# A change to a kernel

A Trainium2 kernel in raw Bass. Each change is traced through the code before it is run; then its result is given, and at the end why.

## The inputs

From the reference program:

~~~python
kernel_name = 'mk_sandwich_d1_jaxref_r4_6e304d'
~~~

The reference program's inputs, by name, type and shape:

~~~text
L0_attn_x: float32 [8, 1024, 256]
L0_attn_norm_w: float32 [256]
L0_attn_in_proj_w: float32 [256, 1024]
L0_attn_conv_w: float32 [512, 1, 4]
L0_attn_conv_b: float32 [512]
L0_attn_A_log: float32 [512, 16]
L0_attn_D: float32 [512]
L0_attn_x_proj_w: float32 [512, 33]
L0_attn_dt_proj_w: float32 [1, 512]
L0_attn_dt_proj_b: float32 [512]
L0_attn_out_proj_w: float32 [512, 256]
L0_ffn_gate_weight: float32 [16, 256]
L0_ffn_e_bias: float32 [16]
L0_ffn_gate_proj: float32 [16, 128, 256]
L0_ffn_up_proj: float32 [16, 128, 256]
L0_ffn_down_proj: float32 [16, 256, 128]
~~~

## The kernel

This version passes the check below. Parts that the changes do not touch are left out, as marked.

~~~python
from contextlib import ExitStack
import numpy as np
import concourse.bass as bass
from concourse import mybir
F32 = mybir.dt.float32
I32 = mybir.dt.int32
ALU = mybir.AluOpType
ACT = mybir.ActivationFunctionType
AX = mybir.AxisListType
P = 128
BATCH, SEQ, DM = (8, 1024, 256)
DI, NS, TAPS = (512, 16, 4)
NE, NG, DE, TOPK, TOPG = (16, 4, 128, 4, 2)
CH = 512
TB = CH // P
KM = DM // P
MT = DI // P
HALVES = SEQ // CH
NC = BATCH * HALVES
SG = 4
CB = P // SG
NSIG = NS // SG
NBETA = P // CB
GPC = MT * NSIG
NGRP = NC * GPC
HIST = TAPS - 1
NH, NTH, NWD = (3, 4, 4)
DVE_CONV = (0, 1)
PE_CONV = (2, 3)
MOFF = 10
LATE2 = GPC - MOFF
# ... lines 32 to 34 left out
assert NSIG == 4 and NBETA == 4 and MT == 4 and NE == GPC and KM == 2 and TB == 4
# ... lines 36 to 39 left out
FREED_BY = dict(xT0='xT0', xT1='xT1', b0='tap0', b1='tap1', b2='raw2', b3='raw3', k2='tap2', k3='tap3', z0='z0', z1='z1', z2='z2', z3='z3', xp='xd', db='dt', r0='rev0', r1='rev1', x0='x2T0', x1='x2T1', rt='ex', ct='cmT')
# ... lines 41 to 58 left out
    def __init__(self, sem, names, first=None):
        self.sem, self.names, self.per, self.first = (sem, names, len(names), first or names)
        assert len(set(names)) == len(names) and set(names) == set(self.first)
    def at(self, c, name):
        return c * self.per + (self.names if c else self.first).index(name) + 1
def sandwich_kernel(nc, x, w_in, w_out, w_gu, w_dn, w_x, w_rt, cols, alog, ebias, consts, sel_dt, out):
    with ExitStack() as ctx:
        def sb(name, shape, dt=F32):
            return ctx.enter_context(nc.sbuf_tensor(name, shape, dt))
        def pb(name):
            return ctx.enter_context(nc.psum_tensor(name, [P, 512], F32))
        def sem(name):
            return ctx.enter_context(nc.semaphore(name))
        def scratch(name, shape):
            return nc.dram_tensor(name, shape, F32, kind='Internal').ap()
        dt_d = scratch('dt_d', (NC * DI, CH))
        dx_d = scratch('dx_d', (NC * DI, CH))
        bc_d = scratch('bc_d', (NC * 2 * NS, CH))
# ... lines 77 to 84 stand in the diff
        Wdn = sb('Wdn', [P, NWD, DM])
        Wx = sb('Wx', [P, MT, 2 * NS + 1])
# ... lines 87 to 96 stand in the diff
        norm_w = Cols[:, MT * (TAPS + 4):MT * (TAPS + 4) + KM]
        ident = Cst[:, 0:P]
# ... lines 99 to 105 stand in the diff
        rn = flat[:, 0:TB * DM].rearrange('p (b h) -> p b h', b=TB)
        xT = sb('xT', [P, KM, CH])
        R = flat[:, 0:8 * TB * NE].rearrange('p (k e) -> p k e', k=8)
        my = sb('my', [P, TB, DM])[:, :, :]
        xd_cm = sb('xd_cm', [64 + NE, CH])
        xd, cmT = (xd_cm[0:2 * NS + 1, :], xd_cm[64:64 + NE, :])
        XB = sb('XB', [P, MT, HIST + CH])
        dt = XB[:, :, HIST:HIST + CH]
        XC = sb('XC', [P, 2, MT, CH])
        SZ = sb('SZ', [P, 2, MT, CH])
# ... lines 116 to 122 left out
        dtr = sb('dtr', [P, 2, NBETA, CH])
        dxr = sb('dxr', [P, 2, NBETA, CH])
        Bb = sb('Bb', [P, NSIG, CH])
        Cb = sb('Cb', [P, NSIG, CH])
        hs = sb('hs', [P, NH, NBETA, CH])
        carry = sb('carry', [P, GPC * NBETA])
        x1 = sb('x1', [P, 2, TB, DM])
        x2T = sb('x2T', [P, 2, KM, CH])
# ... lines 131 to 137 left out
        th = sb('th', [P, NTH, CH])
        cmb = sb('cmb', [P, 2, CH])
# ... lines 140 to 143 left out
        Y, Gp, Up, FP = (pb('Y'), pb('Gp'), pb('Up'), pb('FP'))
        MY = [pb('MY0'), pb('MY1')]
        banks = [FP, Gp, Up, MY[0], MY[1]]
        n_dve = Steps(sem('n_dve'), rsqrt_names('r') + ['nb'])
        e_act = Steps(sem('e_act'), ['sum', 'nm', 'sq', 'var', 'xr'])
        f_act = Steps(sem('f_act'), ['xT0', 'xT1', 'raw0', 'tap0', 'raw1', 'tap1', 'raw2', 'tap2', 'raw3', 'tap3', 'z0', 'silu_x', 'xd', 'dt', 'z1', 'z2', 'z3'],
            ['xT0', 'xT1', 'raw0', 'tap0', 'raw1', 'tap1', 'raw2', 'raw3', 'tap2', 'tap3', 'silu_x', 'z0', 'xd', 'dt', 'z1', 'z2', 'z3'])
        s_gate = sem('s_gate')
# ... lines 152 to 157 stand in the diff
        m_g, m_u, m_d, m_th, m_v, m_w, m_a = (sem(k) for k in ('m_g', 'm_u', 'm_d', 'm_th', 'm_v', 'm_w', 'm_a'))
        z_act = Steps(sem('z_act'), ['my', 'nm', 'sq', 'var', 'zn'])
        z_dve = Steps(sem('z_dve'), rsqrt_names('r') + ['nb'])
        ld_w, ld_w2, w_act, w_dve = (sem(k) for k in ('ld_w', 'ld_w2', 'w_act', 'w_dve'))
        ld_xin = sem('ld_xin')
        ld_x = [sem(f'ld_x{k}') for k in range(2)]
        ld_dt = [sem(f'ld_dt{k}') for k in range(2)]
        ld_dx = [sem(f'ld_dx{k}') for k in range(4)]
        ld_B = [sem(f'ld_B{s}') for s in range(NSIG)]
        ld_C = [sem(f'ld_C{s}') for s in range(NSIG)]
        ld_cm = [sem(f'ld_cm{k}') for k in range(2)]
        ld_wd = [sem(f'ld_wd{k}') for k in range(NWD)]
        st_dt, st_dx, st_xd, st_cm = (sem(k) for k in ('st_dt', 'st_dx', 'st_xd', 'st_cm'))
        st_out = [sem(f'st_out{k}') for k in range(2)]
        dt_0, dx_0, st_dt0, st_dx0 = (sem(k) for k in ('dt_0', 'dx_0', 'st_dt0', 'st_dx0'))
        x1_sum, out_sum, z_add = (sem(k) for k in ('x1_sum', 'out_sum', 'z_add'))
        block = ctx.enter_context(nc.Block())
        early = [(Cst, consts), (Cols, cols), (Win, w_in), (A, alog), (Wx, w_x), (SelDt, sel_dt)]
        late = [(Wout, w_out), (Wrt, w_rt), (Ebias, ebias), (Wgu, w_gu)]
# ... lines 177 to 180 left out
        slots = {GPC + MOFF + q: [q] for q in range(NC * NE)}
        last = GPC * (NC - 1) + MOFF
        for G in range(last, last + NE):
# ... lines 184 to 188 left out
        def groups():
            for p in range(-2, NC + 2):
                for g in range(GPC):
                    yield (p, g, p * GPC + g)
        @block.sync
        def _(sp):
            def load_weights(lot, done):
                for t, src in lot:
                    sp.dma_start(t[tuple((slice(None) for _ in src.shape))], src).then_inc(done, 16)
            def load_xin(c):
                if c > 0:
                    sp.wait_ge(fp_full, filled(c - 3, 'xT1'))
# ... lines 201 to 222 stand in the diff
                sp.dma_start(dxr[:, M % 2, 2 * k:2 * k + 2, :].rearrange('p b t -> p (b t)'), src.unsqueeze(1).broadcast_to([CB, SG, 2 * CH])).then_inc(ld_dx[2 * (M % 2) + k], 16)
            def load_B(c, s):
                if s == 0:
                    sp.wait_ge(st_xd, 16 * (c + 1))
                if c > 0:
                    sp.wait_ge(s_u, c * GPC - NSIG + s + 1)
                src = bc_d.rearrange('(c k s g) t -> c k s g t', c=NC, k=2, s=NSIG)[c, 0, s]
                sp.dma_start(Bb[:, s, :], src.unsqueeze(0).broadcast_to([CB, SG, CH])).then_inc(ld_B[s], 16)
            def load_C(c, s):
                if c > 0:
                    sp.wait_ge(s_c, c * GPC - NSIG + s + 1)
                src = bc_d.rearrange('(c k s g) t -> c k s g t', c=NC, k=2, s=NSIG)[c, 1, s]
                sp.dma_start(Cb[:, s, :], src.unsqueeze(0).broadcast_to([CB, SG, CH])).then_inc(ld_C[s], 16)
# ... lines 236 to 238 left out
                if q >= 2:
                    sp.wait_ge(m_a, q - 1)
                sp.dma_start(cmb[:, q % 2, :], cm_d[q].partition_broadcast(P)).then_inc(ld_cm[q % 2], 16)
            def load_wd(q):
                if q >= NWD:
                    sp.wait_ge(m_d, q - NWD + 1)
                sp.dma_start(Wdn[:, q % NWD, :], w_dn[:, q % NE, :]).then_inc(ld_wd[q % NWD], 16)
            def first_part():
# ... lines 247 to 255 stand in the diff
                load_dt(0)
                load_B(0, 1)
                load_C(0, 0)
# ... lines 259 to 267 stand in the diff
            load_xin(0)
            load_weights(early, ld_w)
            for p, g, G in groups():
                c = p + 1
                for q in experts_at(G - 1):
                    load_cm(q)
                for q in experts_at(G):
                    load_wd(q)
                if p == -1 and g == 8:
                    first_part()
                if in_f(p) and p >= 0:
                    if g == 8:
                        sp.wait_ge(f_act.sem, f_act.at(c, 'xd'))
# ... lines 281 to 290 stand in the diff
                if 0 <= p < NC:
                    M = p * MT
                    if g in (4, 8):
                        load_dt(M + g // NSIG + 1)
                        load_dx(M + g // NSIG + 1, 0)
                        load_dx(M + g // NSIG + 1, 1)
                    if g in (0, 1):
                        load_C(p, g + 2)
# ... lines 299 to 323 left out
                    load_dt(p * MT + 1)
                    load_dx(p * MT + 1, 0)
                    load_dx(p * MT + 1, 1)
                if p == 0 and g == 2:
                    load_weights(late, ld_w2)
            for k in range(2):
                sp.wait_ge(st_out[k], 16 * (NC // 2))
            sp.wait_ge(out_sum, 16 * (NC - 1))
        @block.tensor
        def _(pe):
            pe.wait_ge(ld_w, 16 * len(early))
            def bank_free(p, f):
                k = max((n for n in range(FILL_NO[p, f]) if bank_no(*FILL_AT[n]) == bank_no(p, f)), default=None)
                if k is not None:
                    p0, f0 = FILL_AT[k]
                    if f0 in P_FILLS:
                        pe.wait_ge(p_act.sem, p_act.at(p0 - 1, FREED_BY[f0]))
                    else:
                        pe.wait_ge(f_act.sem, f_act.at(p0 + (2 if f0 in E_FILLS else 1), FREED_BY[f0]))
            def e_turn(p, q):
                c = p + 2
                bank_free(p, f'xT{q}')
                if q == 0:
                    pe.wait_ge(e_act.sem, e_act.at(c, 'xr'))
                for b in range(TB):
                    mm = pe.transpose(bank(p, f'xT{q}')[:, b * P:(b + 1) * P], xin[:, b, q * P:(q + 1) * P], ident)
                mm.then_inc(fp_full, 1)
            def f_in(p, f):
                c = p + (2 if f in E_FILLS else 1)
                bank_free(p, f)
                if f == 'b0':
                    pe.wait_ge(f_act.sem, f_act.at(c, 'xT1'))
                    if c == 0:
                        pe.wait_ge(w_dve, 1)
                c0 = (int(f[1]) + (MT if f[0] == 'z' else 0)) * P
                for q in range(KM):
                    mm = pe.matmul(bank(p, f)[:, :], Win[:, q, c0:c0 + P], xT[:, q, :], start=q == 0, stop=q == KM - 1)
                mm.then_inc(fp_full, 1)
            def f_conv(p, m):
                c = p + 1
                bank_free(p, f'k{m}')
                pe.wait_ge(f_act.sem, f_act.at(c, f'raw{m}'))
                if m == PE_CONV[0] and c > 0:
                    pe.wait_ge(f_dve.sem, f_dve.at(c - 1, 'hist'))
                if m == PE_CONV[0] and c == 0:
                    pe.wait_ge(w_dve, 2)
                for k in range(TAPS):
                    mm = pe.matmul(bank(p, f'k{m}')[:, :], Kdiag[:, PE_CONV.index(m) * TAPS + k, :], XB[:, m, k:k + CH], start=k == 0, stop=k == TAPS - 1)
                mm.then_inc(fp_full, 1)
            def f_x(p):
                c = p + 1
                bank_free(p, 'xp')
                pe.wait_ge(f_act.sem, f_act.at(c, 'silu_x'))
                for m in range(MT):
                    mm = pe.matmul(bank(p, 'xp')[0:2 * NS + 1, :], Wx[:, m, :], XC[:, c % 2, m, :], start=m == 0, stop=m == MT - 1)
                mm.then_inc(fp_full, 1)
            def f_dt(p):
                c = p + 1
                bank_free(p, 'db')
                pe.wait_ge(f_act.sem, f_act.at(c, 'xd'))
                pe.matmul(bank(p, 'db')[:, :], SelDt[:, :], xd[:, :], start=True, stop=True).then_inc(fp_full, 1)
            def p_out(p, k):
                c = p - 1
                bank_free(p, f'r{k}')
                if k == 0:
                    pe.wait_ge(p_act.sem, p_act.at(c, 'xn1'))
                    pe.wait_ge(y_gate, (c + 1) * MT)
                for b in (2 * k, 2 * k + 1):
                    o = FP[:, (b % 2) * DM:(b % 2 + 1) * DM]
                    for m in range(MT):
                        pe.matmul(o, SZ[:, c % 2, m, b * P:(b + 1) * P], Wout[:, m, :], start=m == 0, stop=False)
                    mm = pe.matmul(o, ident, rn[:, b, :], start=False, stop=True)
                mm.then_inc(fp_full, 1)
            def p_turn(p, q):
# ... lines 398 to 401 left out
                for b in range(TB):
                    mm = pe.transpose(FP[:, b * P:(b + 1) * P], rn[:, b, q * P:(q + 1) * P], ident)
                mm.then_inc(fp_full, 1)
            def p_route(p):
# ... lines 406 to 408 left out
                for b in range(TB):
                    for q in range(KM):
                        mm = pe.matmul(FP[:, b * NE:(b + 1) * NE], x2T[:, c % 2, q, b * P:(b + 1) * P], Wrt[:, q, :], start=q == 0, stop=q == KM - 1)
                mm.then_inc(fp_full, 1)
            def p_comb(p):
# ... lines 414 to 416 left out
                for b in range(TB):
                    mm = pe.transpose(FP[0:NE, b * P:(b + 1) * P], comb[:, b * NE:(b + 1) * NE], ident)
                mm.then_inc(fp_full, 1)
            def gate(q):
                c, e = divmod(q, NE)
# ... lines 422 to 425 left out
                for k in range(KM):
                    mm = pe.matmul(Gp[:, :], Wgu[:, k, e, 0:DE], x2T[:, c % 2, k, :], start=k == 0, stop=k == KM - 1)
                mm.then_inc(m_g, 1)
            def up(q):
                c, e = divmod(q, NE)
                if q >= 1:
                    pe.wait_ge(m_w, q)
                for k in range(KM):
                    mm = pe.matmul(Up[:, :], Wgu[:, k, e, DE:2 * DE], x2T[:, c % 2, k, :], start=k == 0, stop=k == KM - 1)
                mm.then_inc(m_u, 1)
            def down(q):
                c, e = divmod(q, NE)
                pe.wait_ge(m_a, q + 1)
                pe.wait_ge(ld_wd[q % NWD], 16 * (q // NWD + 1))
                if e == 0 and c > 0:
                    pe.wait_ge(z_act.sem, z_act.at(c - 1, 'my'))
                for b in range(TB):
                    mm = pe.matmul(MY[b // 2][:, (b % 2) * DM:(b % 2 + 1) * DM], th[:, q % NTH, b * P:(b + 1) * P], Wdn[:, q % NWD, :], start=e == 0 and b % 2 == 0, stop=e == NE - 1 and b % 2 == 1)
                mm.then_inc(m_d, 1)
# ... lines 445 to 459 stand in the diff
                e_turn(-2, 1)
                f_in(-2, 'b0')
                f_in(-2, 'b1')
                f_in(-1, 'b2')
                f_in(-1, 'b3')
                f_conv(-1, 2)
                f_conv(-1, 3)
                f_in(-1, 'z0')
                f_x(-1)
# ... lines 469 to 474 stand in the diff
                f_in(-1, 'b1')
            first_part()
            for p, g, G in groups():
                if p < 0:
                    continue
                F, R_ = (in_f(p), in_p(p))
                now = experts_at(G)
                if p == 1 and g == 2:
                    pe.wait_ge(ld_w2, 16 * len(late))
                if 0 <= G - 2 < NGRP:
                    add_states(G - 2)
                if now:
                    gate(now[0])
                    up(now[0])
# ... lines 489 to 516 left out
                if len(now) == 2:
                    gate(now[1])
                    up(now[1])
        @block.scalar
        def _(act):
            def decay(h):
                G, beta = divmod(h, NBETA)
                M = G // NSIG
                if h % (NSIG * NBETA) == 0:
                    act.wait_ge(ld_dt[M % 2], 16 * (M // 2 + 1))
                if h >= 2:
                    act.wait_ge(s_h, h - 1)
                k = h % (GPC * NBETA)
                act.activation(dA[h % 2][:, :], dtr[:, M % 2, beta, :], ACT.Exp, scale=A[:, k:k + 1]).then_inc(s_dA, 1)
            def tanh(q):
# ... lines 532 to 534 left out
                act.activation(th[:, q % NTH, :], Gp[:, :], ACT.Tanh, scale=0.5).then_inc(m_th, 1)
# ... lines 536 to 539 left out
            def variance(v, sq):
                return act.activation(v, sq, ACT.Copy, scale=1.0 / DM, bias=LN_EPS)
            dx_half = [flat[:, (TB + b) * DM:(TB + b + 1) * DM] for b in range(TB)]
            xb_half = [XB[:, b // 2, HIST + b % 2 * DM:HIST + (b % 2 + 1) * DM] for b in range(TB)]
            def e_sums(c):
                act.wait_ge(ld_xin, 16 * (c + 1))
                for b in range(TB):
                    ins = act.activation(xin[:, b, :], xin[:, b, :], ACT.Copy, accum_out=e_s[:, b:b + 1])
# ... lines 548 to 554 stand in the diff
                squares(xin, n_sq[:, 0:TB], n_nm[:, c % 4, TB:2 * TB], dx_half).then_inc(e_act.sem, 1)
                act.wait_ge(e_act.sem, e_act.at(c, 'sq'))
                act.activation(n_v[:, 0:TB], n_sq[:, 0:TB], ACT.Copy, scale=(1.0 + RMS_EPS) / DM, bias=LN_EPS * RMS_EPS)
                variance(n_v[:, TB:2 * TB], n_sq[:, 0:TB]).then_inc(e_act.sem, 1)
            def e_norm(c):
                act.wait_ge(n_dve.sem, n_dve.at(c, 'nb'))
                for b in range(TB):
                    ins = act.activation(xin[:, b, :], xin[:, b, :], ACT.Identity, scale=n_rs[:, c % 4, b:b + 1], bias=n_nb[:, c % 4, b:b + 1])
                ins.then_inc(e_act.sem, 1)
            def e_xT(p, q):
                act.wait_ge(fp_full, filled(p, f'xT{q}'))
                act.activation(xT[:, q, :], bank(p, f'xT{q}')[:, :], ACT.Copy).then_inc(f_act.sem, 1)
            def f_b(p, m):
                c = p + (2 if m in DVE_CONV else 1)
# ... lines 569 to 575 stand in the diff
                        act.wait_ge(s_y, (c - 2) * GPC + m * NSIG + 1)
                    act.activation(XC[:, c % 2, m, :], bank(p, f'b{m}')[:, :], ACT.Identity, scale=conv_w[:, m, HIST:HIST + 1], bias=conv_b[:, m:m + 1]).then_inc(f_act.sem, 1)
            def f_tap(p, m):
                c = p + 1
                act.wait_ge(fp_full, filled(p, f'k{m}'))
                if c >= 2:
                    act.wait_ge(s_y, (c - 2) * GPC + m * NSIG + 1)
                act.activation(XC[:, c % 2, m, :], bank(p, f'k{m}')[:, :], ACT.Identity, bias=conv_b[:, m:m + 1]).then_inc(f_act.sem, 1)
            def f_z(p, m):
                c = p + 1
                act.wait_ge(fp_full, filled(p, f'z{m}'))
                act.activation(SZ[:, c % 2, m, :], bank(p, f'z{m}')[:, :], ACT.Copy).then_inc(f_act.sem, 1)
            def f_silu(p):
                c = p + 1
                act.wait_ge(f_dve.sem, f_dve.at(c, f'c{HIST - 1}{DVE_CONV[-1]}'))
                act.wait_ge(f_act.sem, f_act.at(c, f'tap{PE_CONV[-1]}'))
                act.activation(XC[:, c % 2, :, :], XC[:, c % 2, :, :], ACT.Silu).then_inc(f_act.sem, 1)
            def f_silu_z(p):
                c = p + 1
                act.wait_ge(f_act.sem, f_act.at(c, 'z3'))
                act.activation(SZ[:, c % 2, :, :], SZ[:, c % 2, :, :], ACT.Silu).then_inc(s_gate, 1)
            def f_xd(p):
# ... lines 598 to 600 left out
                    act.wait_ge(st_xd, 16 * c)
                act.activation(xd[:, :], bank(p, 'xp')[0:2 * NS + 1, :], ACT.Copy).then_inc(f_act.sem, 1)
            def f_softplus(p):
                c = p + 1
                act.wait_ge(fp_full, filled(p, 'db'))
                act.wait_ge(f_dve.sem, f_dve.at(c, 'hist'))
                for m in range(MT):
                    ins = act.activation(dt[:, m, :], bank(p, 'db')[:, :], ACT.Softplus, scale=dt_w[:, m:m + 1], bias=dt_b[:, m:m + 1])
# ... lines 609 to 614 stand in the diff
                act.activation(carry[:, k:k + NBETA], hs[:, G % NH, :, CH - 1], ACT.Copy).then_inc(s_keep, 1)
            def p_xn(p, k):
                c = p - 1
# ... lines 618 to 624 stand in the diff
            def p_rev(p, k):
                act.wait_ge(fp_full, filled(p, f'r{k}'))
                for b in (2 * k, 2 * k + 1):
                    ins = act.activation(rn[:, b, :], FP[:, b % 2 * DM:(b % 2 + 1) * DM], ACT.Copy, accum_out=p_s[:, b:b + 1])
                ins.then_inc(p_act.sem, 1)
            def p_squares(p, k):
                c = p - 1
                act.wait_ge(p_act.sem, p_act.at(c, f'rev{k}'))
                nm = n_nm[:, (p + 2) % 4, 2 * TB:3 * TB]
                act.activation(nm[:, 2 * k:2 * k + 2], p_s[:, 2 * k:2 * k + 2], ACT.Copy, scale=-1.0 / DM).then_inc(p_act.sem, 1)
# ... lines 635 to 647 left out
            def p_ro(p):
                c = p - 1
                act.wait_ge(n_dve.sem, n_dve.at(p + 2, 'nb'))
                for b in range(TB):
                    ins = act.activation(rn[:, b, :], rn[:, b, :], ACT.Identity, scale=n_rs[:, (p + 2) % 4, 2 * TB + b:2 * TB + b + 1], bias=n_nb[:, (p + 2) % 4, 2 * TB + b:2 * TB + b + 1])
                ins.then_inc(p_act.sem, 1)
            def p_x2(p):
                c = p - 1
                act.wait_ge(p_dve.sem, p_dve.at(c, 'Bnb'))
                for b in range(TB):
                    ins = act.activation(rn[:, b, :], x1[:, c % 2, b, :], ACT.Identity, scale=p_w[:, 1, b:b + 1], bias=p_nb[:, b:b + 1])
# ... lines 659 to 665 left out
            def p_sig(p):
                c = p - 1
                act.wait_ge(fp_full, filled(p, 'rt'))
                act.activation(R[:, 0, :], FP[:, 0:TB * NE], ACT.Exp, scale=-1.0).then_inc(p_act.sem, 1)
                act.wait_ge(p_act.sem, p_act.at(c, 'ex'))
                act.activation(R[:, 0, :], R[:, 0, :], ACT.Copy, bias=1.0).then_inc(p_act.sem, 1)
            def p_comb(p):
# ... lines 673 to 676 left out
                for b in range(TB):
                    ins = act.activation(comb[:, b * NE:(b + 1) * NE], picked[:, b, 0:NE], ACT.Copy, scale=R[:, 7, 2 * TB + b:2 * TB + b + 1])
                ins.then_inc(p_act.sem, 1)
            def p_cmT(p):
# ... lines 681 to 683 left out
                act.activation(cmT[:, :], FP[0:NE, :], ACT.Copy, scale=0.5).then_inc(p_act.sem, 1)
            def z_my(c):
                p = c + 2
                act.wait_ge(m_d, (c + 1) * NE)
                if c > 0:
                    act.wait_ge(out_sum, 16 * c)
                for b in range(TB):
                    ins = act.activation(my[:, b, :], MY[b // 2][:, b % 2 * DM:(b % 2 + 1) * DM], ACT.Copy, accum_out=z_s[:, 0, b:b + 1])
# ... lines 692 to 701 stand in the diff
                act.activation(nm, z_s[:, 0, :], ACT.Copy, scale=-1.0 / DM).then_inc(z_act.sem, 1)
                act.wait_ge(z_act.sem, z_act.at(c, 'nm'))
                squares(my, sq, nm, waste).then_inc(z_act.sem, 1)
                act.wait_ge(z_act.sem, z_act.at(c, 'sq'))
                variance(v, sq).then_inc(z_act.sem, 1)
            def z_norm(c):
                if c < NC - 2:
                    act.wait_ge(n_dve.sem, n_dve.at(c + 5, 'nb'))
# ... lines 710 to 713 left out
                for b in range(TB):
                    ins = act.activation(my[:, b, :], my[:, b, :], ACT.Identity, scale=rs[:, b:b + 1], bias=nb[:, b:b + 1])
                ins.then_inc(z_act.sem, 1)
            def first_part():
# ... lines 718 to 742 left out
                act.wait_ge(w_dve, 3)
# ... lines 744 to 748 left out
            for p, g, G in groups():
# ... lines 750 to 752 left out
                if 0 <= p < NC:
                    decay(G * NBETA + 2)
                    decay(G * NBETA + 3)
# ... lines 756 to 777 left out
                if g == 5 and 0 <= p - 3 < NC - 2:
                    z_norm(p - 3)
                if g == 12 and NC - 2 <= p - 2 < NC:
                    z_squares(p - 2)
                if 0 <= G + 1 < NGRP:
                    decay((G + 1) * NBETA)
                    decay((G + 1) * NBETA + 1)
                if experts_at(G):
# ... lines 786 to 791 stand in the diff
                if F and g in (0, 4):
                    f_b(p, 2 + g // 4)
                if F and g == 1:
                    f_tap(p, PE_CONV[0])
                if R_ and g in (0, 1):
                    p_xn(p, g)
                if 0 <= p + 2 < NC and g == 2:
                    e_sums(p + 2)
# ... lines 800 to 808 left out
                    f_silu(p)
                if F and g == 7:
                    f_xd(p)
                if R_ and g == 8:
                    p_x2T(p, 1)
                if in_e(p) and g == 8:
                    e_norm(p + 2)
                if F and g == 9:
# ... lines 817 to 822 stand in the diff
                    f_z(p, 2)
                if g == 11 and 0 <= p - 2 < NC:
                    z_my(p - 2)
                if g == 12 and NC - 2 <= p - 2 < NC:
                    z_norm(p - 2)
                if in_e(p) and g == 12:
                    e_xT(p, 0)
                if F and g == 13:
# ... lines 831 to 834 left out
        def _(pool):
            def weigh(q):
                pool.wait_ge(m_w, q + 1)
                pool.wait_ge(ld_cm[q % 2], 16 * (q // 2 + 1))
                pool.tensor_tensor(th[:, q % NTH, :], th[:, q % NTH, :], cmb[:, q % 2, :], ALU.mult).then_inc(m_a, 1)
# ... lines 840 to 843 left out
            def read_out(G):
                c, m, s = (G // GPC, G // NSIG % MT, G % NSIG)
                if m == 0:
                    pool.wait_ge(ld_C[s], 16 * (c + 1))
                if c % HALVES < HALVES - 1:
                    pool.wait_ge(s_keep, c // HALVES * GPC + G % GPC + 1)
                else:
                    pool.wait_ge(s_h, (G + 1) * NBETA)
                pool.tensor_tensor(hs[:, G % NH, :, :], hs[:, G % NH, :, :], Cb[:, s, :].unsqueeze(1).broadcast_to([P, NBETA, CH]), ALU.mult).then_inc(s_c, 1)
            for p, g, G in groups():
# ... lines 854 to 857 left out
                if 0 <= G < NGRP:
                    pool.wait_ge(s_u, G + 1)
                for q in experts_at(G - 2):
                    weigh(q)
                if 0 <= G - 1 < NGRP:
                    read_out(G - 1)
        @block.vector
        def _(dve):
            def prepare():
                dve.wait_ge(ld_w, 16 * len(early))
# ... lines 868 to 875 stand in the diff
                dve.memset(picked[:, :, NE:], 1e-20)
                dve.memset(XB[:, :, 0:HIST], 0.0).then_inc(w_dve, 1)
                dve.wait_ge(w_act, 1)
                dve.tensor_scalar(A[:, :], A[:, :], -1.0, None, ALU.mult).then_inc(w_dve, 1)
                dve.wait_ge(w_dve, 3)
            def newton(steps, c, tag, v, y, a):
                def done(name):
                    dve.wait_ge(steps.sem, steps.at(c, f'{tag}_{name}'))
                dve.tensor_scalar(y.bitcast(I32), v.bitcast(I32), -0.5, RSQRT_MAGIC, ALU.mult, ALU.add).then_inc(steps.sem, 1)
                done('guess')
                dve.scalar_tensor_tensor(out=a, in0=y, scalar=-RSQRT_K, in1=y, op0=ALU.mult, op1=ALU.mult).then_inc(steps.sem, 1)
                done('a0')
                dve.tensor_tensor(a, a, v, ALU.mult).then_inc(steps.sem, 1)
                done('t0')
                dve.scalar_tensor_tensor(out=a, in0=a, scalar=1.25 / RSQRT_K, in1=a, op0=ALU.add, op1=ALU.mult).then_inc(steps.sem, 1)
                done('q0')
                dve.scalar_tensor_tensor(out=y, in0=a, scalar=1.875, in1=y, op0=ALU.add, op1=ALU.mult).then_inc(steps.sem, 1)
                done('y0')
                dve.scalar_tensor_tensor(out=a, in0=y, scalar=-0.5, in1=y, op0=ALU.mult, op1=ALU.mult).then_inc(steps.sem, 1)
                done('a1')
                dve.tensor_tensor(a, a, v, ALU.mult).then_inc(steps.sem, 1)
                done('t1')
                dve.scalar_tensor_tensor(out=y, in0=a, scalar=1.5, in1=y, op0=ALU.add, op1=ALU.mult).then_inc(steps.sem, 1)
                done('y1')
            def norms(p):
# ... lines 901 to 910 left out
                dve.tensor_tensor(n_nb[:, i % 4, c0:c1], n_nm[:, i % 4, c0:c1], n_rs[:, i % 4, c0:c1], ALU.mult).then_inc(n_dve.sem, 1)
            def conv(p, m):
                c = p + 1
                dve.wait_ge(f_act.sem, f_act.at(c, f'tap{m}'))
                if m == DVE_CONV[0] and c > 0:
                    dve.wait_ge(f_dve.sem, f_dve.at(c - 1, 'hist'))
                xc = XC[:, c % 2, m, :]
                for k in range(HIST):
                    if k > 0:
                        dve.wait_ge(f_dve.sem, f_dve.at(c, f'c{k - 1}{m}'))
                    dve.scalar_tensor_tensor(out=xc, in0=XB[:, m, k:k + CH], scalar=conv_w[:, m, k:k + 1], in1=xc, op0=ALU.mult, op1=ALU.add).then_inc(f_dve.sem, 1)
            def keep_history(p):
# ... lines 923 to 925 left out
                if c % HALVES < HALVES - 1:
                    dve.tensor_scalar(XB[:, :, 0:HIST], XB[:, :, CH:CH + HIST], 1.0, None, ALU.mult).then_inc(f_dve.sem, 1)
                else:
                    dve.memset(XB[:, :, 0:HIST], 0.0).then_inc(f_dve.sem, 1)
            def f_dx(p):
                c = p + 1
                if c == 0:
                    dve.wait_ge(dt_0, 1)
                    dve.tensor_tensor(DX[:, 0, :], dt[:, 0, :], XC[:, 0, 0, :], ALU.mult).then_inc(dx_0, 1)
                dve.wait_ge(f_act.sem, f_act.at(c, 'dt'))
                if in_p(p):
                    dve.wait_ge(p_act.sem, p_act.at(p - 1, 'comb'))
                if c == 0:
                    dve.tensor_tensor(DX[:, 1:, :], dt[:, 1:, :], XC[:, 0, 1:, :], ALU.mult).then_inc(f_dve.sem, 1)
                else:
                    dve.tensor_tensor(DX[:, :, :], dt, XC[:, c % 2, :, :], ALU.mult).then_inc(f_dve.sem, 1)
            def inputs(G):
                c, M, s = (G // GPC, G // NSIG, G % NSIG)
                if s == 0:
                    for k in range(2):
                        dve.wait_ge(ld_dx[2 * (M % 2) + k], 16 * (M // 2 + 1))
                if M % MT == 0:
                    dve.wait_ge(ld_B[s], 16 * (c + 1))
                if G >= NH:
                    dve.wait_ge(s_y, G - NH + 1)
                dve.tensor_tensor(hs[:, G % NH, :, :], dxr[:, M % 2, :, :], Bb[:, s, :].unsqueeze(1).broadcast_to([P, NBETA, CH]), ALU.mult).then_inc(s_u, 1)
            def scan(G, beta):
                c, h = (G // GPC, G * NBETA + beta)
                k = G % GPC * NBETA + beta
                if beta == 0:
                    dve.wait_ge(s_u, G + 1)
                first = 0.0
                if c % HALVES:
                    if beta == 0:
                        dve.wait_ge(s_keep, c // HALVES * GPC + G % GPC + 1)
                    first = carry[:, k:k + 1]
                dve.wait_ge(s_dA, h + 1)
                hv = hs[:, G % NH, beta, :]
                dve.tensor_tensor_scan(hv, dA[h % 2][:, :], hv, first, ALU.mult, ALU.add).then_inc(s_h, 1)
            def y_out(G):
                c, m = (G // GPC, G // NSIG % MT)
# ... lines 967 to 969 left out
                dve.tensor_tensor(SZ[:, c % 2, m, :], Y[:, :], SZ[:, c % 2, m, :], ALU.mult).then_inc(y_gate, 1)
            def p_scale2(p):
# ... lines 972 to 974 left out
                dve.tensor_tensor(p_nb[:, :], n_nm[:, c % 4, TB:2 * TB], p_w[:, 1, :], ALU.mult).then_inc(p_dve.sem, 1)
            NGB = TB * NG
            den, score, sfc, tmp, eq, le, cs = (R[:, k, :] for k in range(7))
            q4 = sfc.rearrange('p (g e) -> p g e', e=NE // NG)
# ... lines 979 to 982 left out
            g_j = gv.unsqueeze(2).broadcast_to([P, TB, NG, NG])
            g_i = gv.unsqueeze(3).broadcast_to([P, TB, NG, NG])
            bg = before_g.rearrange('p (i j) -> p i j', i=NG).unsqueeze(1).broadcast_to([P, TB, NG, NG])
            over = flat[:, 5 * TB * NE:7 * TB * NE].rearrange('p (b i k j) -> p b i k j', b=TB, i=NG, k=2)
            gg, ge = (over[:, :, :, k, :] for k in range(2))
            t4 = tmp.rearrange('p (g e) -> p g e', e=NE // NG)
            per_b = lambda v: v.rearrange('p (b e) -> p b e', b=TB)
            wide = lambda v: v.unsqueeze(2).broadcast_to([P, TB, NE])
# ... lines 991 to 993 left out
            def route_groups(p):
# ... lines 995 to 1006 left out
                done('hs')
# ... lines 1008 to 1012 left out
                dve.tensor_tensor(ge, ge, bg, ALU.mult).then_inc(p_dve.sem, 1)
                done('gq')
                dve.tensor_reduce(gr, flat[:, 5 * TB * NE:7 * TB * NE].rearrange('p (g j) -> p g j', j=2 * NG), AX.X, ALU.add).then_inc(p_dve.sem, 1)
                done('gr')
                dve.scalar_tensor_tensor(out=t4, in0=gr.unsqueeze(2).broadcast_to([P, NGB, NE // NG]), scalar=float(TOPG), in1=q4, op0=ALU.is_lt, op1=ALU.mult).then_inc(p_dve.sem, 1)
            def route_experts(p):
# ... lines 1019 to 1030 left out
                dve.tensor_tensor_scan(cs, not_first, eq, 0.0, ALU.mult, ALU.add).then_inc(p_dve.sem, 1)
# ... lines 1032 to 1034 left out
                dve.tensor_tensor(eq, cs, eq, ALU.mult).then_inc(p_dve.sem, 1)
# ... lines 1036 to 1038 left out
                dve.scalar_tensor_tensor(out=chosen, in0=per_b(eq), scalar=1.0, in1=per_b(score), op0=ALU.add, op1=ALU.mult).then_inc(p_dve.sem, 1)
# ... lines 1040 to 1043 left out
            def expert_gate(q):
                dve.wait_ge(m_th, q + 1)
                dve.scalar_tensor_tensor(out=th[:, q % NTH, :], in0=th[:, q % NTH, :], scalar=1.0, in1=Gp[:, :], op0=ALU.add, op1=ALU.mult).then_inc(m_v, 1)
            def expert_up(q):
                dve.wait_ge(m_u, q + 1)
                dve.wait_ge(m_v, q + 1)
                dve.tensor_tensor(th[:, q % NTH, :], Up[:, :], th[:, q % NTH, :], ALU.mult).then_inc(m_w, 1)
            def z_scale(c):
# ... lines 1052 to 1054 left out
                dve.tensor_tensor(z_nb[:, :], z_s[:, 2, :], z_w[:, 1, :], ALU.mult).then_inc(z_dve.sem, 1)
# ... lines 1056 to 1062 left out
            for p, g, G in groups():
# ... lines 1064 to 1081 left out
                if g != 9 and G % NSIG == 1 and 0 <= G - 2 < NGRP:
                    y_out(G - 2)
                if F and g in (2, 3):
                    conv(p, g - 2)
# ... lines 1086 to 1096 left out
                if g == 9 and 0 <= G - 2 < NGRP:
# ... lines 1098 to 1106 left out
                if 0 <= G + 1 < NGRP:
                    inputs(G + 1)
def kernel(**inputs):
    import concourse.bacc as bacc
    from concourse.bass_utils import run_bass_kernel_spmd
    g = {k.removeprefix('L0_'): np.asarray(v) for k, v in inputs.items()}
    tiles = lambda a: np.ascontiguousarray(a.reshape(-1, P, *a.shape[1:]).swapaxes(0, 1))
    eye = np.eye(P, dtype=np.float32)
# ... lines 1115 to 1133 stand in the diff
        a = np.ascontiguousarray(a)
        feed[f'in_{name}'] = a
        args.append(nc.dram_tensor(f'in_{name}', a.shape, mybir.dt.from_np(a.dtype), kind='ExternalInput').ap())
    o = nc.dram_tensor('out_0', (BATCH * SEQ, DM), F32, kind='ExternalOutput').ap()
    sandwich_kernel(nc, *args, o)
    r = run_bass_kernel_spmd(nc, [feed], core_ids=[0])
    return r.results[0]['out_0'].reshape(BATCH, SEQ, DM)
~~~

## The check

Each version is built for the chip and then run in the instruction-level simulator with its race detector on. The run must end, and the outputs must be finite and agree with the reference within bounds. A version can fail by a data race, a semaphore race, a deadlock, NaN or inf, wrong values, a read of memory that it has not written, or a refusal by the build. The simulator fills memory that was never written with NaN and refuses most reads of bytes that still belong to an earlier tile.

## Change 1, to the kernel above

~~~diff
--- before.py
+++ after.py
@@ -77,8 +77,8 @@
         cm_d = scratch('cm_d', (NC * NE, CH))
         def tokens(t, c):
             return t.rearrange('(c b p) h -> c p b h', b=TB, p=P)[c]
-        def channels(t, c):
-            return t.rearrange('(c m p) t -> c p m t', m=MT, p=P)[c]
+        def channels(t, c, b):
+            return t.rearrange('(c m k b) t -> c b k m t', m=MT, k=CB, b=NBETA)[c, b]
         Win = sb('Win', [P, KM, 2 * DI])
         Wout = sb('Wout', [P, MT, DM])
         Wgu = sb('Wgu', [P, KM, NE, 2 * DE])
@@ -87,10 +87,9 @@
         Wrt = sb('Wrt', [P, KM, NE])
         Cols = sb('Cols', [P, MT * (TAPS + 4) + KM])
         A = sb('A', [P, GPC * NBETA])
-        Ddiag = sb('Ddiag', [P, MT, P])
         Kdiag = sb('Kdiag', [P, len(PE_CONV) * TAPS, P])
         Ebias = sb('Ebias', [P, TB * NE])
-        Cst = sb('Cst', [P, P + CB + NG * NG + TB * NE + P])
+        Cst = sb('Cst', [P, P + CB + NG * NG + TB * NE])
         SelDt = sb('SelDt', [2 * NS + 1, P])
         conv_w = Cols[:, 0:MT * TAPS].rearrange('p (m k) -> p m k', m=MT)
         conv_b, dt_w, dt_b, d_col = (Cols[:, MT * (TAPS + k):MT * (TAPS + k + 1)] for k in range(4))
@@ -99,7 +98,6 @@
         sel_y = Cst[:, P:P + CB]
         before_g = Cst[:, P + CB:P + CB + NG * NG]
         not_first = Cst[:, P + CB + NG * NG:P + CB + NG * NG + TB * NE]
-        to_y = Cst[:, P + CB + NG * NG + TB * NE:]
         xin = sb('xin', [P, TB, DM])
         DX = sb('DX', [P, MT, CH])
         flat = DX[:, :, :].rearrange('p m t -> p (m t)')
@@ -152,6 +150,7 @@
         f_dve = Steps(sem('f_dve'), [f'c{k}{m}' for m in DVE_CONV for k in range(HIST)] + ['hist', 'dx'])
         fp_full = sem('fp_full')
         s_u, s_dA, s_h, s_keep, s_c, s_y, y_gate = (sem(k) for k in ('s_u', 's_dA', 's_h', 's_keep', 's_c', 's_y', 'y_gate'))
+        y_first, y_seed = (sem('y_first'), sem('y_seed'))
         route = ['score', 'sfc', 'ps', 'hs', 'gs', 'geq', 'ggt', 'gq', 'gr', 'tmp', 'top', 'le', 'eq', 'nle', 'cs', 'ok', 'oke', 'sel', 'w', 'ws', 'wr']
         p_dve = Steps(sem('p_dve'), rsqrt_names('q') + ['Bnb'] + route)
         p_act = Steps(sem('p_act'), ['xn0', 'xn1', 'rev0', 'nm0', 'rev1', 'nm1', 'sq', 'var', 'ro', 'sq2', 'var2', 'x2', 'x2T0', 'x2T1', 'ex', 'sig', 'comb', 'cmT'])
@@ -201,22 +200,22 @@
                 sp.dma_start(xin[:, :, :], tokens(x, c)).then_inc(ld_xin, 16)
             def load_dt(M):
                 if M == 0:
-                    sp.wait_ge(st_dt0, 16)
+                    sp.wait_ge(st_dt0, 16 * NBETA)
                 elif M == 1:
-                    sp.wait_ge(st_dt, 16)
+                    sp.wait_ge(st_dt, 16 * NBETA)
                 elif M % MT == 0:
-                    sp.wait_ge(st_dt, 16 * (M // MT + 1))
+                    sp.wait_ge(st_dt, 16 * NBETA * (M // MT + 1))
                 if M >= 2:
                     sp.wait_ge(s_dA, (M - 1) * NSIG * NBETA)
                 src = dt_d.rearrange('(M c b) t -> M c (b t)', b=NBETA, c=CB)[M]
                 sp.dma_start(dtr[:, M % 2, :, :].rearrange('p b t -> p (b t)'), src.unsqueeze(1).broadcast_to([CB, SG, NBETA * CH])).then_inc(ld_dt[M % 2], 16)
             def load_dx(M, k):
                 if M == 0:
-                    sp.wait_ge(st_dx0, 16)
+                    sp.wait_ge(st_dx0, 16 * NBETA)
                 elif M == 1:
-                    sp.wait_ge(st_dx, 16)
+                    sp.wait_ge(st_dx, 16 * NBETA)
                 elif M % MT == 0:
-                    sp.wait_ge(st_dx, 16 * (M // MT + 1))
+                    sp.wait_ge(st_dx, 16 * NBETA * (M // MT + 1))
                 if M >= 2:
                     sp.wait_ge(s_u, (M - 1) * NSIG)
                 src = dx_d.rearrange('(M c k b) t -> M k c (b t)', k=2, b=2, c=CB)[M, k]
@@ -247,9 +246,11 @@
                 sp.wait_ge(f_act.sem, f_act.at(0, 'xd'))
                 sp.dma_start(bc_d.rearrange('(c r) t -> c r t', c=NC)[0], xd[0:2 * NS, :]).then_inc(st_xd, 16)
                 sp.wait_ge(dt_0, 1)
-                sp.dma_start(channels(dt_d, 0)[:, 0, :], dt[:, 0, :]).then_inc(st_dt0, 16)
+                for b in range(NBETA):
+                    sp.dma_start(channels(dt_d, 0, b)[:, 0, :], dt[b * CB:(b + 1) * CB, 0, :]).then_inc(st_dt0, 16)
                 sp.wait_ge(dx_0, 1)
-                sp.dma_start(channels(dx_d, 0)[:, 0, :], DX[:, 0, :]).then_inc(st_dx0, 16)
+                for b in range(NBETA):
+                    sp.dma_start(channels(dx_d, 0, b)[:, 0, :], DX[b * CB:(b + 1) * CB, 0, :]).then_inc(st_dx0, 16)
                 load_B(0, 0)
                 load_dx(0, 0)
                 load_dx(0, 1)
@@ -259,9 +260,11 @@
                 sp.wait_ge(f_act.sem, f_act.at(0, 'dt'))
                 sp.wait_ge(ld_dx[1], 16)
                 sp.wait_ge(ld_dt[0], 16)
-                sp.dma_start(channels(dt_d, 0)[:, 1:, :], dt[:, 1:, :]).then_inc(st_dt, 16)
+                for b in range(NBETA):
+                    sp.dma_start(channels(dt_d, 0, b)[:, 1:, :], dt[b * CB:(b + 1) * CB, 1:, :]).then_inc(st_dt, 16)
                 sp.wait_ge(f_dve.sem, f_dve.at(0, 'dx'))
-                sp.dma_start(channels(dx_d, 0)[:, 1:, :], DX[:, 1:, :]).then_inc(st_dx, 16)
+                for b in range(NBETA):
+                    sp.dma_start(channels(dx_d, 0, b)[:, 1:, :], DX[b * CB:(b + 1) * CB, 1:, :]).then_inc(st_dx, 16)
                 load_B(0, 2)
                 load_C(0, 1)
                 load_B(0, 3)
@@ -281,10 +284,12 @@
                         sp.dma_start(bc_d.rearrange('(c r) t -> c r t', c=NC)[c], xd[0:2 * NS, :]).then_inc(st_xd, 16)
                     if g == 10:
                         sp.wait_ge(f_act.sem, f_act.at(c, 'dt'))
-                        sp.dma_start(channels(dt_d, c), dt).then_inc(st_dt, 16)
+                        for b in range(NBETA):
+                            sp.dma_start(channels(dt_d, c, b), dt[b * CB:(b + 1) * CB, :, :]).then_inc(st_dt, 16)
                     if g == 11:
                         sp.wait_ge(f_dve.sem, f_dve.at(c, 'dx'))
-                        sp.dma_start(channels(dx_d, c), DX[:, :, :]).then_inc(st_dx, 16)
+                        for b in range(NBETA):
+                            sp.dma_start(channels(dx_d, c, b), DX[b * CB:(b + 1) * CB, :, :]).then_inc(st_dx, 16)
                 if in_p(p) and g == 10:
                     sp.wait_ge(p_act.sem, p_act.at(p - 1, 'cmT'))
                     sp.dma_start(cm_d.rearrange('(c e) t -> c e t', c=NC)[p - 1], cmT[:, :]).then_inc(st_cm, 16)
@@ -445,15 +450,10 @@
             def add_states(G):
                 c, m, s = (G // GPC, G // NSIG % MT, G % NSIG)
                 if s == 0:
-                    if G > 0:
-                        pe.wait_ge(y_gate, G // NSIG)
-                    pe.wait_ge(f_act.sem, f_act.at(c, 'silu_x'))
-                    if G == 0:
-                        pe.wait_ge(w_dve, 2)
-                    pe.matmul(Y[:, :], Ddiag[:, m, :], XC[:, c % 2, m, :], start=True, stop=False)
+                    pe.wait_ge(y_seed, G // NSIG + 1)
                 pe.wait_ge(s_c, G + 1)
                 for beta in range(NBETA):
-                    mm = pe.matmul(Y[beta * CB:(beta + 1) * CB, :], sel_y, hs[:, G % NH, beta, :], start=False, stop=s == NSIG - 1, tile_position=(0, beta * CB))
+                    mm = pe.matmul(Y[beta * CB:(beta + 1) * CB, :], sel_y, hs[:, G % NH, beta, :], start=False, stop=s == NSIG - 1, tile_position=(0, beta * CB), skip_group_check=True)
                 mm.then_inc(s_y, 1)
             def first_part():
                 e_turn(-2, 0)
@@ -469,6 +469,7 @@
                 f_dt(-1)
                 for m in range(1, MT):
                     f_in(-1, f'z{m}')
+                pe.matmul(Y[:, :], ident, Win[:, 0, 0:CH], start=True, stop=True).then_inc(y_first, 1)
                 e_turn(-1, 0)
                 e_turn(-1, 1)
                 f_in(-1, 'b0')
@@ -548,7 +549,7 @@
                 ins.then_inc(e_act.sem, 1)
             def e_squares(c):
                 if c >= 2:
-                    act.wait_ge(st_dx, 16 * min(c - 1, NC))
+                    act.wait_ge(st_dx, 16 * NBETA * min(c - 1, NC))
                 act.wait_ge(e_act.sem, e_act.at(c, 'sum'))
                 act.activation(n_nm[:, c % 4, 0:2 * TB].rearrange('p (k b) -> p k b', k=2), e_s[:, :].unsqueeze(1).broadcast_to([P, 2, TB]), ACT.Copy, scale=-1.0 / DM).then_inc(e_act.sem, 1)
                 act.wait_ge(e_act.sem, e_act.at(c, 'nm'))
@@ -569,7 +570,7 @@
                 act.wait_ge(fp_full, filled(p, f'b{m}'))
                 if m == 0 and c > 0:
                     act.wait_ge(f_dve.sem, f_dve.at(c - 1, 'dx'))
-                    act.wait_ge(st_dt, 16 * c)
+                    act.wait_ge(st_dt, 16 * NBETA * c)
                 act.activation(XB[:, m, HIST:], bank(p, f'b{m}')[:, :], ACT.Copy).then_inc(f_act.sem, 1)
                 if m in DVE_CONV:
                     if c >= 2:
@@ -609,6 +610,14 @@
                     if c == 0 and m == 0:
                         ins.then_inc(dt_0, 1)
                 ins.then_inc(f_act.sem, 1)
+            def y_begin(M):
+                c, m = divmod(M, MT)
+                act.wait_ge(f_act.sem, f_act.at(c, 'silu_x'))
+                if M > 0:
+                    act.wait_ge(y_gate, M)
+                else:
+                    act.wait_ge(y_first, 1)
+                act.activation(Y[:, :], XC[:, c % 2, m, :], ACT.Identity, scale=d_col[:, m:m + 1]).then_inc(y_seed, 1)
             def keep_ends(G):
                 k = G % GPC * NBETA
                 act.wait_ge(s_h, (G + 1) * NBETA)
@@ -618,7 +627,7 @@
                 if k == 0:
                     act.wait_ge(ld_x[c % 2], 16 * (c // 2 + 1))
                     act.wait_ge(n_dve.sem, n_dve.at(c, 'nb'))
-                    act.wait_ge(st_dx, 16 * min(p + 1, NC))
+                    act.wait_ge(st_dx, 16 * NBETA * min(p + 1, NC))
                 for b in (2 * k, 2 * k + 1):
                     ins = act.activation(rn[:, b, :], x1[:, c % 2, b, :], ACT.Identity, scale=n_rs[:, c % 4, TB + b:TB + b + 1], bias=n_nb[:, c % 4, TB + b:TB + b + 1])
                 ins.then_inc(p_act.sem, 1)
@@ -692,10 +701,10 @@
                 ins.then_inc(z_act.sem, 1)
             def z_squares(c):
                 if c < NC - 2:
-                    act.wait_ge(st_dx, 16 * min(c + 4, NC))
+                    act.wait_ge(st_dx, 16 * NBETA * min(c + 4, NC))
                     nm, sq, waste, v = (n_nm[:, (c + 5) % 4, 3 * TB:], n_sq[:, 2 * TB:], dx_half, n_v[:, 3 * TB:])
                 else:
-                    act.wait_ge(st_dt, 16 * NC)
+                    act.wait_ge(st_dt, 16 * NBETA * NC)
                     act.wait_ge(f_dve.sem, f_dve.at(NC - 1, 'dx'))
                     nm, sq, waste, v = (z_s[:, 2, :], z_s[:, 1, :], xb_half, z_w[:, 0, :])
                 act.wait_ge(z_act.sem, z_act.at(c, 'my'))
@@ -786,6 +795,8 @@
                     tanh(experts_at(G)[0])
                 if 0 <= p < NC and p % HALVES < HALVES - 1:
                     keep_ends(G)
+                if g in (1, 5, 13) and 0 <= G - 1 < NGRP:
+                    y_begin((G - 1) // NSIG)
                 if p == 0 and g == 0:
                     f_b(-1, 0)
                     f_b(-1, 1)
@@ -817,6 +828,8 @@
                     f_softplus(p)
                 if R_ and g == 9:
                     p_comb(p)
+                if g == 9 and 0 <= G - 1 < NGRP:
+                    y_begin((G - 1) // NSIG)
                 if R_ and g == 10:
                     p_cmT(p)
                 if F and g == 11:
@@ -868,8 +881,6 @@
                 for q in range(KM):
                     ins = dve.tensor_scalar(Win[:, q, :], Win[:, q, :], norm_w[:, q:q + 1], None, ALU.mult)
                 ins.then_inc(w_dve, 1)
-                for m in range(MT):
-                    dve.tensor_scalar(Ddiag[:, m, :], to_y, d_col[:, m:m + 1], None, ALU.mult)
                 for m in PE_CONV:
                     for k in range(TAPS):
                         dve.tensor_scalar(Kdiag[:, PE_CONV.index(m) * TAPS + k, :], ident, conv_w[:, m, k:k + 1], None, ALU.mult)
@@ -1115,19 +1126,16 @@
     order = list(range(1, 2 * NS + 1)) + [0]
     gate = g['ffn_gate_proj'].transpose(2, 0, 1)
     up = g['ffn_up_proj'].transpose(2, 0, 1)
-    alog = g['attn_A_log'].reshape(MT, CB, NBETA, NSIG, SG).transpose(1, 4, 0, 3, 2).reshape(P, GPC * NBETA)
+    alog = g['attn_A_log'].reshape(MT, NBETA, CB, NSIG, SG).transpose(2, 4, 0, 3, 1).reshape(P, GPC * NBETA)
     col = lambda a: tiles(a.reshape(DI, 1))[:, :, 0]
     conv = tiles(g['attn_conv_w'].reshape(DI, TAPS)).reshape(P, MT * TAPS)
     j_ = np.arange(NG)
-    y_order = np.arange(P).reshape(CB, NBETA).T.reshape(-1)
-    all_y = (np.arange(MT)[:, None] * P + y_order[None, :]).reshape(-1)
-    w_in = np.concatenate([g['attn_in_proj_w'][:, :DI], g['attn_in_proj_w'][:, DI:][:, all_y]], axis=1)
-    w_out = g['attn_out_proj_w'][all_y]
+    w_in, w_out = (g['attn_in_proj_w'], g['attn_out_proj_w'])
     before_g = (j_[None, :] < j_[:, None]).astype(np.float32).reshape(1, -1)
     not_first = np.tile((np.arange(NE) > 0).astype(np.float32), TB).reshape(1, -1)
     sel_dt = np.zeros((2 * NS + 1, P), np.float32)
     sel_dt[2 * NS] = 1.0
-    arrays = dict(x=np.ascontiguousarray(g['attn_x'].reshape(BATCH * SEQ, DM)), w_in=tiles(w_in), w_out=tiles(w_out), w_gu=tiles(np.concatenate([gate, up], axis=2)), w_dn=np.ascontiguousarray(g['ffn_down_proj'].transpose(2, 0, 1)), w_x=tiles(g['attn_x_proj_w'][:, order]), w_rt=tiles(np.ascontiguousarray(g['ffn_gate_weight'].T)), cols=np.concatenate([conv, col(g['attn_conv_b']), col(g['attn_dt_proj_w']), col(g['attn_dt_proj_b']), col(g['attn_D']), tiles(g['attn_norm_w'].reshape(DM, 1))[:, :, 0]], axis=1), alog=alog, ebias=np.broadcast_to(np.tile(g['ffn_e_bias'], TB), (P, TB * NE)), consts=np.concatenate([eye, np.repeat(np.eye(CB, dtype=np.float32), SG, axis=0), np.broadcast_to(before_g, (P, NG * NG)), np.broadcast_to(not_first, (P, TB * NE)), eye[:, y_order]], axis=1), sel_dt=sel_dt)
+    arrays = dict(x=np.ascontiguousarray(g['attn_x'].reshape(BATCH * SEQ, DM)), w_in=tiles(w_in), w_out=tiles(w_out), w_gu=tiles(np.concatenate([gate, up], axis=2)), w_dn=np.ascontiguousarray(g['ffn_down_proj'].transpose(2, 0, 1)), w_x=tiles(g['attn_x_proj_w'][:, order]), w_rt=tiles(np.ascontiguousarray(g['ffn_gate_weight'].T)), cols=np.concatenate([conv, col(g['attn_conv_b']), col(g['attn_dt_proj_w']), col(g['attn_dt_proj_b']), col(g['attn_D']), tiles(g['attn_norm_w'].reshape(DM, 1))[:, :, 0]], axis=1), alog=alog, ebias=np.broadcast_to(np.tile(g['ffn_e_bias'], TB), (P, TB * NE)), consts=np.concatenate([eye, np.repeat(np.eye(CB, dtype=np.float32), SG, axis=0), np.broadcast_to(before_g, (P, NG * NG)), np.broadcast_to(not_first, (P, TB * NE))], axis=1), sel_dt=sel_dt)
     nc = bacc.Bacc('TRN2', target_bir_lowering=False, num_devices=1, dynamic_dma_scratch_size=2048)
     feed, args = ({}, [])
     for name, a in arrays.items():
~~~

### Trace

1. The hunks in the diff's order.
   - `channels(t, c, b)` splits a 128-row block as `(k b)`, k=32, b=4.
   - `Ddiag`, the last P columns of `Cst`, and `to_y` go.
   - New semaphores `y_first` and `y_seed`.
   - SP waits on `st_dt0`, `st_dt`, `st_dx0`, `st_dx` are multiplied by NBETA. Each of those stores becomes four DMAs of 32 partitions.
   - `add_states` drops the D matmul, the `y_gate`, `silu_x` and `w_dve` waits, gains `y_seed`, and its matmuls gain `skip_group_check=True`.
   - PE `first_part` gains a matmul with start=True into `Y`.
   - ACT waits on `st_dx`/`st_dt` are scaled. `y_begin` is added and called at g = 1, 5, 13 and, later in the body, 9.
   - DVE `prepare` loses the `Ddiag` build.
   - Host: `alog` order, natural `w_in`/`w_out`, narrower `consts`.

2. Channel permutation. Piece b stores `dt[b*CB:(b+1)*CB, :, :]`, so channel b*32+k lands in row m*128+4k+b. `load_dt` reads `'(M c b) t -> M c (b t)'` and broadcasts over SG, so partition 4k+g, slot beta, holds row 4k+beta, which is channel beta*32+k. `load_dx` reads `'(M c k b) t'` with k=2, b=2: beta = 2k'+b', the same rows. Example: channel 37 is b=1, k=5, row 21, loaded to partitions 20..23, beta 1. `sel_y` folds partitions 20..23 into column 5, and the output slice `Y[beta*CB:...]` gives row 32+5 = 37. `Y` is therefore in natural order.

3. Do the other operands agree with natural order? `alog.reshape(MT, NBETA, CB, NSIG, SG).transpose(2, 4, 0, 3, 1)` gives axes (CB, SG, MT, NSIG, NBETA). Column m*16+s*4+beta, partition 4k+g, is A of channel beta*32+k, matching `k = h % (GPC * NBETA)`. `SZ` comes from natural z columns of `w_in`, `Wout` rows are natural, `XC` and `d_col` were always natural. The permutation closes on both sides.

4. Shapes. `channels(dt_d, c, b)` is [32, 4, 512] and the source is [32, 4, 512]. In `first_part`, `[:, 0, :]` is [32, 512] and `[:, 1:, :]` is [32, 3, 512], matching their sources. `Cst` is 128+32+16+64 = 240 columns and the concatenated `consts` has the same four parts. SBUF only shrinks.

5. Store counts. Each semaphore gets 4*16 = 64 per chunk. Chunk 0: `st_dt0` 64 for m=0, `st_dt` 64 for m=1..3. `load_dt(1)` waits 64, and `load_dt(4)` waits 16*4*2 = 128, chunk 1's total. For the last chunk, `load_dt(60)` waits 1024, all 16 chunks. All are full sums.

6. Can a full sum be met early by a later chunk's increments, as the Trainium skill's DMA page warns for DMAs that share a semaphore? The four pieces of one chunk may finish in any order, but only their total is awaited. It is enough that the next chunk is not in flight. `f_b` for chunk c waits `64*c`; chunk c's `dt` store needs `f_act` 'dt' of c, which ACT produces after that wait. `e_squares(c)` waits 64*(c-1); the store of chunk c-1's DX is issued at g==11 of p = c-2. Chunk 1 (c=2, p=0) is typical. `p_xn` waits 64*(p+1) at g 0; chunk p+1's DX needs 'dt' from ACT at g 9. `z_squares` at p = c+2 waits 64*min(p+2, NC) at g 15; chunk p+2's DX needs 'dt' from ACT at g 9 of p+1, likewise. The call site of the non-tail `z_squares` is left out, but `z_norm(p - 3)` at g 5 follows it.

7. Does `st_dt` still cover the `st_dt0` pieces before `XB[:, 0]` is overwritten? `load_dt(0)` waits 64 on `st_dt0`, and SP waits `ld_dt[0]` before issuing the `st_dt` pieces. DX has `load_dx(0, ...)` waiting 64 on `st_dx0` first. Closed.

8. Written bits of `Y`. `pe.matmul(Y[:, :], ident, Win[:, 0, 0:CH], start=True, stop=True)` covers 128 partitions and 512 fp32 columns, exactly one bank, so every bit is set. The Trainium skill's PSUM page says ScalarE writes neither set nor clear bits, and that a matmul without `first_mm` adds onto engine-written data where the bit is set. No later start=True goes to `Y`: `banks` holds FP, Gp, Up, MY0, MY1, and `add_states` uses start=False throughout. Bits stay set to group 255, so the seed D*x survives at every M. The stop flag has no effect on bits. The seed is nonzero, the case that page warns about, but the known bit state answers the warning.

9. Are the priming matmul's inputs ready? `ident` comes with `ld_w`, waited at PE's start. `Win` is scaled by DVE under `w_dve` 1, awaited in `f_in(-2, 'b0')`. The product is finite and `y_begin(0)` overwrites it after `y_first`.

10. Ordering on the `Y` bank. M=0: PE prime, `y_first` 1, ACT seed, `y_seed` 1, PE groups 0..3, DVE `y_out`, `y_gate` 1. M=1: ACT waits `y_gate` 1, PE waits `y_seed` 2. M=63: ACT waits `y_gate` 63, PE waits `y_seed` 64. The waits of `y_out` are in left-out lines, unchanged, with `s_y` still counting groups. Each pair of engines alternates, so no collision.

11. `XC` reuse. `f_b` and `f_tap` for c wait `s_y >= (c-2)*GPC + m*NSIG + 1`. That group's matmuls followed `y_seed`, incremented when ACT finished reading `XC[:, c % 2, m, :]`. The `silu_x` read is covered by `f_act.at(c, 'silu_x')`. Closed.

12. Removed waits. PE's `w_dve` 2 is still taken by `f_conv`; the `w_dve` increments (Win, XB memset, A) are unchanged. `f_x` waits for `silu_x` itself, and `p_out` waits for `y_gate` itself.

13. Deadlock? `y_begin(M)` runs on ACT at G = 4M+1 and waits for `y_out(4M-1)`, which DVE runs in its iteration G. That needs PE `add_states(G-2)`, at the top of PE iteration G, and Pool `read_out(G-2)` in iteration G-1, which needs `keep_ends(G-2)` or scans. At G=5 these are group 3's: all its decays and `keep_ends(3)` are earlier on ACT. Scans of G use decays at the top of ACT iteration G, before `y_begin`. `add_states(4M)` needs the seed only in PE iteration 4M+2. M=0 waits only for `y_first`, and the PE work before it does not need ACT work after G=1.

14. At g == 9 DVE calls `y_out` late, and `f_dx` follows it at g == 10, needing 'dt' and 'comb'. ACT's second call stands after `f_softplus(p)` and `p_comb(p)`, so both are given before it blocks. At G=253 two experts run: the first `tanh` precedes `y_begin`. Where the second expert's `tanh` and DVE part stand is left out, so a cycle there cannot be excluded or shown.

15. Operand legality. The ACT write is fp32 to PSUM with a [P,1] scale, allowed. `tile_position=(0, beta*CB)` matches output starts 0/32/64/96. The effect of `skip_group_check` in the builder is not stated by the Trainium skill; its name fits accumulation outside a declared group.

16. Weighing. No printed line gives a fault. The riskiest new access is accumulation onto ACT's seed in `Y`. It is closed by the one start=True matmul that sets all bits and by `pe.wait_ge(y_seed, G // NSIG + 1)`. The residual risk is a wait cycle through left-out lines. The forecast is a pass.

Verdict before the run: it passes the check (chance of passing: 85 in 100).

### Result

The version passed the check. It also gave the right result on a Trainium2 chip.

## Why change 1 passed

A near version failed with a data race:

~~~text
RaceCondition: Single-core race (core 0)
WRITE(Win) without proper synchronization with prior op READ(Win) which is PE instruction #1, but this WRITE is only synchronized with PE instructions through #0.
Prior Instruction I-2138 :  PE Matmult wait:S[ld_w]>=96 out=[dt.float32@Y_set:[[512, 128], [1, 512]]] in=[dt.float32@Win_set:[[2048, 128], [1, 512]], dt.float32@Cst_set:[[240, 128], [1, 128]]] start_tensor_calc=True stop_tensor_calc=True tile_size=(128, 128) tile_position=(0, 0)  update:S[y_first]++1
[cut]
~~~

From that version to this one:

~~~diff
--- before.py
+++ after.py
@@ -338,5 +338,4 @@
         def _(pe):
             pe.wait_ge(ld_w, 16 * len(early))
-            pe.matmul(Y[:, :], ident, Win[:, 0, 0:CH], start=True, stop=True).then_inc(y_first, 1)
             def bank_free(p, f):
                 k = max((n for n in range(FILL_NO[p, f]) if bank_no(*FILL_AT[n]) == bank_no(p, f)), default=None)
@@ -471,4 +470,5 @@
                 for m in range(1, MT):
                     f_in(-1, f'z{m}')
+                pe.matmul(Y[:, :], ident, Win[:, 0, 0:CH], start=True, stop=True).then_inc(y_first, 1)
                 e_turn(-1, 0)
                 e_turn(-1, 1)
~~~

The easiest place to break is the new priming matmul `pe.matmul(Y[:, :], ident, Win[:, 0, 0:CH], start=True, stop=True)`. It has two jobs. It sets the written bits of the whole `Y` bank, so that the later start=False matmuls add onto the seed that ScalarE writes; the PSUM skill page says ScalarE writes leave those bits alone. It also reads `Win`, which VectorE rescales in place by `norm_w` in `prepare`.

In the near version this matmul stood directly after `pe.wait_ge(ld_w, 16 * len(early))`. VectorE starts its rescale on the same semaphore, so nothing ordered the read before the write. The message names that pair: WRITE(Win) against PE instruction #1, waiting only on `S[ld_w]>=96`.

In this version the matmul stands in `first_part` after `f_in(-2, 'b0')`, whose `pe.wait_ge(w_dve, 1)` is met by `ins.then_inc(w_dve, 1)` on the last rescale. The read therefore follows the write. The seed is then ordered by `act.wait_ge(y_first, 1)` and `pe.wait_ge(y_seed, G // NSIG + 1)`. The deciding rule, that a read and a write of the same bytes on two engines need a semaphore between them, comes from the message and the skill pages.

The trace in hindsight. The forecast was right. Steps 8 to 10 decided it: bits, `Win` readiness and the alternation on `Y`. Step 9 closed the near version's race with the right line, though step 16 ranked the seed's accumulation as riskier.

Step 6's conclusion holds. The call site of the non-tail `z_squares` is left out; it is at p = c+2, one p before `z_norm(p - 3)`, and the index `(c + 5) % 4` in `z_squares` is the `(p + 2) % 4` of that next p. `min(c + 4, NC)` is then min(p + 2, NC) at p = c+2.

Step 13 is false in "M=0 waits only for `y_first`": `y_begin(0)` also waits for `f_act.at(c, 'silu_x')` with c = 0. That adds no cycle, because ScalarE itself gives this step for chunk 0 earlier, before the 'xd' that SP's first part awaits.

No number recounted on the printed lines is wrong. Steps 10, 13 and 14 leaned on left-out lines; step 14's "At G=253 two experts run" cannot be checked, since the body of `for G in range(last, last + NE)` is not printed. The passing run settles step 14's possible wait cycle and step 15's doubt over `skip_group_check`. The chip run, reported separately, also gave the right result.

To carry over. When an instruction is added early to prime PSUM written bits, check that each SBUF operand it borrows is ordered against any in-place rewrite by another engine, not merely loaded. Check too that the written bits are set wherever a ScalarE seed is accumulated onto, as one start=True matmul over the bank does here, and that nothing, such as a later start=True, clears them in between.
